# A change to a kernel

A Trainium2 kernel in raw Bass. Each change is traced through the code before it is run; then its result is given, and at the end why.

## The inputs

From the reference program:

~~~python
kernel_name = 'mk_vit_tower_d2_tok_img768_r4_172b73'
~~~

The reference program's inputs, by name, type and shape:

~~~text
x: float32 [128, 3, 64, 64]
L0_tok_ln_gamma: float32 [3840]
L0_tok_ln_beta: float32 [3840]
L0_tok_W: float32 [192, 3840]
L0_tok_b: float32 [192]
L0_attn_w_qkv: float32 [576, 192]
L0_attn_b_qkv: float32 [576]
L0_attn_w_proj: float32 [192, 192]
L0_attn_b_proj: float32 [192]
L0_ffn_gate_w: float32 [192, 4]
L0_ffn_gate_b: float32 [4]
L0_ffn_gate_center: float32 [4]
L0_ffn_w1: float32 [4, 192, 768]
L0_ffn_b1: float32 [4, 768]
L0_ffn_w2: float32 [4, 768, 192]
L0_ffn_b2: float32 [4, 192]
L1_attn_w_key: float32 [512, 192]
L1_attn_w_value: float32 [512, 192]
L1_attn_w_query: float32 [512, 192]
L1_attn_w_gate: float32 [8, 192]
L1_attn_w_out: float32 [192, 512]
L1_ffn_w_fc: float32 [192, 6144]
L1_ffn_w_proj: float32 [6144, 192]
L1_ffn_w_gate: float32 [192, 8]
~~~

## The kernel

This version passes the check below. Parts that the changes do not touch are left out, as marked.

~~~python
from contextlib import ExitStack
import concourse.bass as bass
from concourse import mybir
F32 = mybir.dt.float32
BF16 = mybir.dt.bfloat16
I32 = mybir.dt.int32
I16 = mybir.dt.int16
U32 = mybir.dt.uint32
ALU = mybir.AluOpType
ACT = mybir.ActivationFunctionType
AX = mybir.AxisListType
IMGS, CH, SIDE = 128, 3, 64
PATCH = 16
GRID = SIDE // PATCH
NTOK = GRID * GRID
TOKS = IMGS * NTOK
DIM = 192
# ... lines 18 to 22 left out
HEADS, HD = 12, 16
# ... lines 24 to 28 left out
E0, E1 = 4, 8
HID = 768
HCH = HID // 128
UPW = HID + HID // 2
TILES0 = (TOKS + E0 * 127) // 128
TILES1 = (2 * TOKS + E1 * 127) // 128
NH1, DK1 = 8, 64
C_ID, C_TRI, C_ONE = 0, 128, 256
# ... lines 37 to 43 left out
C_END = C_SEG + E0 * 16 + E1 * 32
# ... lines 45 to 59 left out
def build(nc, x_strips, x_blocks, tok_w, tok_w_un, tok_gb, tok_b, consts, qkv_w, qkv_b, proj_w, proj_b,
          gate0_w, gate0_b, ffn0_a, ffn0_b, ffn0_2, ffn0_b2, lin_q, lin_kT, lin_vT, lin_oT, lin_gT,
          gate1_w, ffn1_a, ffn1_b, ffn1_2, rows0, rows1, made0, made1, out):
    with ExitStack() as ctx:
# ... lines 64 to 66 left out
        def sem(name):
            if name not in sems:
                sems[name] = ctx.enter_context(nc.semaphore(name))
            return sems[name]
        cst = sb("cst", [128, C_END])
        h = sb("h", [128, NTOK, DIM])
        xn = sb("xn", [128, NTOK, DIM])
# ... lines 74 to 77 left out
        def view(off, shape, dt=F32, parts=slice(0, 128)):
            words = 1
            for n in shape:
                words *= n
            if dt in (BF16, I16):
                words //= 2
            v = arena[parts, off:off + words]
            if dt != F32:
                v = v.bitcast(dt)
            if len(shape) == 2:
                v = v.rearrange("p (a b) -> p a b", a=shape[0])
            if len(shape) == 3:
                v = v.rearrange("p (a b c) -> p a b c", a=shape[0], b=shape[1])
            if len(shape) == 4:
                v = v.rearrange("p (a b c d) -> p a b c d", a=shape[0], b=shape[1], c=shape[2])
            return v
        ident = cst[:, C_ID:C_ID + 128]
# ... lines 95 to 133 left out
        F1 = dict(n=1, E=E1, sel=2, tiles=TILES1, rows=K1, w1a=ffn1_a, w1b=ffn1_b, w2=view(0, [E1 * HCH * DIM]),
                  seg=C_SEG + E0 * 16, src=rows1, made=made1)
        F0 = dict(n=0, E=E0, sel=1, tiles=TILES0, rows=K1 + 1, w1a=ffn0_a, w1b=ffn0_b, w2=view(f0_at, [E0 * HCH * DIM]),
                  seg=C_SEG, src=rows0, made=made0)
        b2_all = low.rearrange("p a b -> p (a b)")[:, 512:512 + E0 * DIM]
        up_at = f0_at + E0 * HCH * DIM
        w_up = view(up_at, [6, UPW])
        assert up_at + 6 * UPW <= 33024
        b1_rows = sb("b1_rows", [E0 * HCH, 128])
        b1_all = sb("b1_all", [128, E0 * HCH])
        gate_w0 = [sb("gate0_w0", [128, E0]), sb("gate1_w0", [128, E1])]
        gate_w1 = [sb("gate0_w1", [128, E0]), sb("gate1_w1", [128, E1])]
        gate_c = sb("gate_c", [128, E0])
        gate_neg = [[sb(f"gate{n}_neg{c}", [rows, E]) for c, rows in enumerate((128, K1))] for n, E in enumerate((E0, E1))]
        gate_b = sb("gate_b", [128, E0])
        rt = sb("rt", [128, 1664])
        from_i = sb("from_i", [128, 40], I32)
        to_i = sb("to_i", [128, 40], I32)
        iota_bf = sb("iota_bf", [128, 128], BF16)
        below_bf, ones_bf = sb("below_bf", [128, 128], BF16), sb("ones_bf", [128, 128], BF16)
        te_i = sb("te_i", [1, 4, 40], I32)
        pk = sb("pk", [128, 2, NTOK])
        xnf = xn[:].rearrange("p a b -> p (a b)")
        hT = xnf[:, 2 * HID:4 * HID].rearrange("p (a b) -> p a b", a=2)
        sT = xnf[:, 0:1536].rearrange("p (a b) -> p a b", a=6)
# ... lines 159 to 164 stand in the diff
        wkT0 = view(at, [512]); at += 512
        wkT1 = view(at, [512]); at += 512
        wvT0 = view(at, [512]); at += 512
        wvT1 = view(at, [512]); at += 512
        woT = view(at, [4, DIM]); at += 4 * DIM
        wgT0 = view(at, [8]); at += 8
        wgT1 = view(at, [8]); at += 8
        wgx0 = view(at, [8, 16]); at += 128
        wgx1 = view(at, [8, 16]); at += 128
        k0bd = view(at, [4, 32]); at += 128
        v0bd = view(at, [4, 32]); at += 128
        A0 = view(at, [128]); at += 128
        A1 = view(at, [128]); at += 128
        Bo = view(at, [DIM]); at += DIM
        PT = view(at, [TOKS]); at += TOKS
        ltmp = view(at, [64]); at += 64
        first0 = view(at, [NTOK]); at += NTOK
        first1 = view(at, [NTOK]); at += NTOK
# ... lines 183 to 211 left out
        S = view(12288, [16, HEADS * 16]); S_odd = view(18432, [16, HEADS * 16])
# ... lines 213 to 225 left out
        ps = ctx.enter_context(nc.psum_tensor("ps", [128, 8, 512], F32))
# ... lines 227 to 232 left out
        def o1_of(tq):
            return o1[:, 4 * tq:4 * tq + 4, :].rearrange("p j (h d) -> p h j d", h=HEADS)
        half_ps = [ps[:, b:b + 3, :].rearrange("p a b -> p (a b)") for b in (0, 5)]
        block = ctx.enter_context(nc.Block())
        def sum_ps(name, j):
            return ps[:, SUM_AT[name] + j // 2, DIM * (j % 2):DIM * (j % 2) + DIM]
        def tok_ps(t):
            return sum_ps(f"y{t // GRID}", t % GRID)
        def of_row(x, i):
            return x.rearrange("p (b t) -> p b t", t=NTOK)[:, :, 4 * i:4 * i + 4]
        def of_keys(kk, which, i):
            return kk.rearrange("p x (s a t) -> p x s a t", s=4, a=2)[:, :, which, :, 4 * i:4 * i + 4]
        def of_pairs(ap, odd):
            return ap.rearrange("p (x o a t) -> p x o a t", o=2, a=2, t=ap.shape[1] // IMGS)[:, :, odd]
        def turn_bank(stage, i):
            return 2 * (i % 2) + (2 if stage == 3 else 0)
        def xT1_half(stage, i):
            r = 64 * (i % 2) if stage == 2 else 0
# ... lines 251 to 256 stand in the diff
            return ps[:, 4, at:at + E], ps[0:K1, 4, at + E:at + 2 * E]
        def lg_of(n, E):
            return logit_ps(n)[:, :, 0, :]
        def logit_ps(n):
            banks = (ps[:, 4:8, :].rearrange("p a b -> p (a b)"), ps[:, 1, :])[n]
            return banks.rearrange("p (t r e) -> p t r e", t=NTOK, e=(E0, E1)[n])
        def repeated(ap, width):
            n = ap.shape[1]
            return ap.unsqueeze(1).to_broadcast([ap.shape[0], width // n, n])
        def qk_ps(n, parts):
            return ps[parts, QK_BANKS[n], :]
        @block.sync
        def _(sp):
            def weights_in(b):
                if inner(b):
                    sp.dma_start(w_un[:, 3 * b:3 * b + 3, :], tok_w_un[:, 3 * b:3 * b + 3, :]).then_inc(sem(f"w_in{b}"), 16)
                for P in range(2):
                    k = w_chunk(P, b)
# ... lines 275 to 320 left out
            def rows_out(F):
                for i in range(4):
                    sp.wait_ge(sem("xn_act"), 4 * (1 + F["n"]) + i + 1)
                    sp.dma_start(F["src"].rearrange("(b t) c -> b t c", t=NTOK)[:, 4 * i:4 * i + 4, :],
# ... lines 325 to 338 left out
            def outputs_in(F):
# ... lines 340 to 344 left out
                per = F["sel"] * NTOK // pieces
                for i in range(pieces):
                    r = slice(per * i, per * (i + 1))
                    sp.dma_start(got[n][:, r, :], made[:, r, :]).then_inc(sem(f"back_{i}"), 16)
# ... lines 349 to 354 left out
            for c in range(2):
                sp.wait_ge(sem("h_row"), c + 1)
                sp.dma_start(made0[0:TOKS, :].rearrange("(b t) c -> b t c", t=NTOK)[:, 8 * c:8 * c + 8, :],
                             h[:, 8 * c:8 * c + 8, :]).then_inc(sem("made_set"), 16)
            rows_out(F0)
            up_weights(F0)
            for dst, src in ((wqn, lin_q), (wkT0, lin_kT[0:128]), (wkT1[0:K1], lin_kT[128:DIM]), (wvT0, lin_vT[0:128]),
                             (wvT1[0:K1], lin_vT[128:DIM]), (woT, lin_oT), (wgT0, lin_gT[0:128]), (wgT1[0:K1], lin_gT[128:DIM])):
                sp.dma_start(dst, src).then_inc(sem("lin_in"), 16)
            outputs_in(F0)
            for k in range(6):
                sp.wait_ge(sem("a_ps0"), 2 * (TILES0 - (TILES0 - 1 - k) % 6))
                weights_of(F1, k, HID * k)
            for e in range(0, E1, 2):
                a, b = e * HCH * DIM, (e + 2) * HCH * DIM
                sp.dma_start(F1["w2"][:, a:b], ffn1_2[:, a:b]).then_inc(sem("ffn_in1"), 16)
            rows_out(F1)
            up_weights(F1)
# ... lines 373 to 378 stand in the diff
        def _(pool):
            steps = [0]
            def link(ins):
                steps[0] += 1
                ins.then_inc(sem("pool_step"), 1)
                pool.wait_ge(sem("pool_step"), steps[0])
            pool.memset(xT1[K1:128, :], 1.0).then_inc(sem("pool_set"), 1)
            pool.wait_ge(sem("pool_set"), 1)
            link(pool.memset(wnat[96:128, 5:7, :], 0.0))
            for w in gate_w1:
                pool.memset(w[K1:128], 0.0).then_inc(sem("pool_set"), 1)
            pool.memset(wnat[64:128, 4, :], 0.0).then_inc(sem("pool_set"), 1)
            pool.wait_ge(sem("pool_set"), 4)
            pool.wait_ge(sem("w_row"), 1)
            for n, (P, b) in enumerate(TRIPLES + [(None, 0), (None, 1)]):
                half = slice(3 * (n % 2), 3 * (n % 2) + 3)
                if n < 8:
                    k = w_chunk(P, b)
# ... lines 397 to 434 left out
        def _(act):
            steps = [0]
            def link(ins):
                steps[0] += 1
                ins.then_inc(sem("act_step"), 1)
                act.wait_ge(sem("act_step"), steps[0])
            act.wait_ge(sem("gb_in"), 16)
            for P, b in TRIPLES:
                k = w_chunk(P, b)
                act.wait_ge(sem(f"w_in{b}"), 48 if inner(b) else 32)
                for c in range(k, k + 3):
                    ins = act.activation(wg[:, c, :], w_sh[:, c, :], ACT.Copy, scale=gb[:, c:c + 1])
                ins.then_inc(sem("wg_scaled"), 1)
            for n, (P, b) in enumerate(TRIPLES + [(None, 0), (None, 1)]):
                if n >= 4:
                    act.wait_ge(sem("beta_added"), n - 3)
                for c in range(3):
                    src, col = (w_un[:, 3 * b + c, :], 54 + 3 * b + c) if P is None else (w_sh[:, w_chunk(P, b) + c, :], 30 + w_chunk(P, b) + c)
                    ins = act.activation((prod if n > 1 else sum_b)[:, 3 * (n % 2) + c, :], src, ACT.Copy, scale=gb[:, col:col + 1])
                ins.then_inc(sem("beta_scaled"), 1)
            act.wait_ge(sem("tok_bc_ps"), 1)
            act.activation(tok_bc[:], ps[:, 4:6, 0:DIM], ACT.Copy).then_inc(sem("tok_bc_ready"), 1)
# ... lines 457 to 469 left out
            def turned(n):
                i = TOK_ROWS[n]
                act.wait_ge(sem("xT_ps"), n + 1)
                for x, rws, off in ((xT0, slice(0, 128), 0), (xT1, slice(0, K1), 1)):
                    if n < 3 or off == 0:
                        act.activation(of_row(x[rws], i), ps[rws, TURN_AT[i] + off, :].rearrange("p (j b) -> p b j", j=4),
                                       ACT.Copy).then_inc(sem(f"xT{off}_ready"), 1)
                if n % 2:
                    act.activation(x_high[:, n // 2].rearrange("p (b j) -> p b j", j=4),
                                   ps[0:K1, TURN_AT[i] + 1, :].rearrange("p (j b) -> p b j", j=4), ACT.Copy).then_inc(sem("x_high"), 1)
# ... lines 480 to 484 left out
            for t in range(5):
                ins = act.activation(wnat[:, t, :], wnat[:, t, :], ACT.Copy, scale=stat[:, 80 + t:81 + t])
            ins.then_inc(sem("wfq_ready"), 1)
            act.wait_ge(sem("wT_ps"), 1)
            act.activation(wT0[:, 0:512], ps[:, 6, :], ACT.Copy)
            act.activation(wT0[:, 512:576], ps[:, 7, 0:64], ACT.Copy).then_inc(sem("wT_ready"), 1)
            for half in range(2):
                ins = act.activation(wT1[64 * half:64 * half + 64, 0:384], ps[0:K1, 2, 0:384], ACT.Copy)
            ins.then_inc(sem("wT_ready"), 1)
            act.activation(wT1[0:K1, 384:512], ps[0:K1, 2, 384:512], ACT.Copy)
            act.activation(wT1[0:K1, 512:576], ps[0:K1, 3, 0:64], ACT.Copy).then_inc(sem("wT_ready"), 1)
            def transposed(stage):
                for i in range(4):
                    bank = turn_bank(stage, i)
                    act.wait_ge(sem("xT_ps"), 4 * stage + i + 1)
                    act.activation(xT0[:, 512 * i:512 * i + 512], ps[:, bank, :], ACT.Copy).then_inc(sem("xT0_ready"), 1)
                    act.activation(xT1_half(stage, i), ps[0:K1, bank + 1, :], ACT.Copy).then_inc(sem("xT1_ready"), 1)
# ... lines 502 to 513 left out
            def values(start, end):
                for n in range(12 + start, 12 + end):
                    act.wait_ge(sem("qkv_ps"), n + 1)
                    act.activation(v_sb[:, 2 * (n - 12):2 * (n - 12) + 2, :],
                                   ps[:, V_BANKS[n - 12], 0:2 * DIM].rearrange("p (a b) -> p a b", a=2),
                                   ACT.Copy, scale=0.5).then_inc(sem("v_act"), 1)
            def scores(g):
                act.wait_ge(sem("s_ps"), g + 1)
                src = ps[:, 4 * (g % 2):4 * (g % 2) + 3, :].rearrange("p r (a t c) -> p a t r c", a=2, t=4)
                for odd, (dst, mask) in enumerate(((S, mask_a), (S_odd, mask_b))):
                    ins = act.activation(dst[:, 4 * g:4 * g + 4, :].rearrange("p t (r c) -> p t r c", r=3), src[:, odd], ACT.Copy, scale=mask)
# ... lines 525 to 542 left out
            for c in range(2):
                for x, col in ((0, 69 + 16 + c), (1, 96 + c), (2, 98 + c)):
                    act.activation(wrow[:, c, x, :], ones[0:96, :], ACT.Copy, scale=stat[0:96, col:col + 1])
            act.wait_ge(sem("gate_in"), 96)
            for n in range(2):
                act.activation(gate_neg[n][0][:], gate_w0[n][:], ACT.Copy, scale=-1 / DIM)
                ins = act.activation(gate_neg[n][1][:], gate_w1[n][0:K1], ACT.Copy, scale=-1 / DIM)
# ... lines 550 to 557 left out
            def on_diagonal(j, part):
                act.wait_ge(sem("r_ready"), 1)
                b = part_of[part][1]
                act.activation(vbd[:, b, j, :], v_rows[:, b], ACT.Copy, scale=stat[:, 244 + j:245 + j]).then_inc(sem("v_act"), 1)
            def powers(part):
                act.wait_ge(sem("q_ready"), part + 1)
                act.activation(half_ps[part].bitcast(I32), nq[:, part_of[part][0]], ACT.Copy,
# ... lines 565 to 573 left out
            def thirds(part):
                act.wait_ge(sem("ratio"), part + 1)
                c = part_of[part][0]
                act.activation(Ee[:, c], Ee[:, c].bitcast(I32), ACT.Copy, scale=4 / 3).then_inc(sem("thirds"), 1)
# ... lines 578 to 596 left out
            for n in range(2):
                g0, g1 = gate_ps(n)
                act.activation(gate_w0[n][:], g0, ACT.Copy)
                ins = act.activation(gate_w1[n][0:K1], g1, ACT.Copy)
            ins.then_inc(sem("gate_out"), 1)
            act.wait_ge(sem("o_read"), 1)
            act.activation(o_first, half_ps[0], ACT.Copy).then_inc(sem("o_copied"), 1)
# ... lines 604 to 611 left out
            for tq in range(4):
                act.wait_ge(sem("aqT_ps"), tq + 1)
                act.activation(turned_to(aqT1[0:K1], tq), turned_from(ps[0:K1, 6 + tq % 2, :].bitcast(BF16)[:, 0:512]),
                               ACT.Copy).then_inc(sem("aq_act"), 1)
# ... lines 616 to 620 left out
            def hot_rows(F):
                hot = in_tile(F)
                act.wait_ge(sem("hot"), F["n"] + 1)
                act.activation(hot[:, :, 1, :], hot[:, :, 0, :], ACT.Copy, scale=cst[:, C_P:C_P + 1]).then_inc(sem("hot_rows"), 1)
                act.activation(stat[:, 499:500], cst[:, C_P:C_P + 1], (ACT.Gelu, ACT.Gelu_apprx_tanh)[F["n"]])
            def gelus(F):
                n, N = F["n"], F["tiles"]
                def tile(k, u):
                    at_least(act, sem(f"b_ps{n}"), k - 1)
                    if n == 0:
                        e = act.value_load(te_i[0:1, 3, bass.ds(k, 1)], min_val=0, max_val=(E0 - 1) * HCH)
# ... lines 632 to 652 left out
            gelus(F0)
            transposed(2)
            act.wait_ge(sem("near_xn"), 6)
            for t in range(NTOK // 2):
                ins = act.activation(h[:, t, :], h[:, t, :], ACT.Identity, bias=stat[:, 480 + t:481 + t], scale=stat[:, 448 + t:449 + t])
            ins.then_inc(sem("h_plus"), 1)
            act.wait_ge(sem("lin_ab"), 1)
            def blocks(rws, bank):
                return ps[rws, bank, :].rearrange("p (c s) -> p c s", c=4)[:, :, 0:32]
            act.activation(A0.rearrange("p (c s) -> p c s", c=4), blocks(slice(0, 128), 0), ACT.Copy)
            for n in range(2):
                ins = act.activation(A1[64 * n:64 * n + 64].rearrange("p (c s) -> p c s", c=4), blocks(slice(0, K1), 1), ACT.Copy)
            ins.then_inc(sem("lin_a"), 1)
            act.wait_ge(sem("exp_in"), 1)
            act.activation(stat[:, 501:502], stat[:, 500:501], ACT.Exp, scale=-1.0).then_inc(sem("exp_out"), 1)
            transposed(3)
            act.wait_ge(sem("exp_in"), 2)
            d16 = rt[:, 432:448]
            act.activation(d16, d16, ACT.Exp).then_inc(sem("exp_out"), 1)
# ... lines 672 to 677 stand in the diff
                for _ in range(count):
                    pe.transpose(ps[:, bank, 0:128], ones, ident)
            def transposes(i):
                pe.wait_ge(sem("xn_ready"), i + 1)
                pe.wait_ge(sem("xn_act"), i + 1)
                row = TOK_ROWS[i]
                bank = TURN_AT[row]
                if i == 1:
                    pe.wait_ge(sem("xT0_ready"), 1)
                    pe.wait_ge(sem("xT1_ready"), 1)
                for j in range(4):
                    pe.transpose(ps[:, bank, 128 * j:128 * j + 128], xn[:, 4 * row + j, 0:128], ident)
                for j in range(4):
                    mm = pe.transpose(ps[0:K1, bank + 1, 128 * j:128 * j + 128], xn[:, 4 * row + j, 128:DIM], ident)
                mm.then_inc(sem("xT_ps"), 1)
            def turn_rows(stage, i, ready):
                pe.wait_ge(sem("h_row"), ready)
                if i >= 2:
# ... lines 696 to 698 left out
                for j in range(4):
                    pe.transpose(ps[:, bank, 128 * j:128 * j + 128], h[:, 4 * i + j, 0:128], ident)
                for j in range(4):
                    mm = pe.transpose(ps[0:K1, bank + 1, 128 * j:128 * j + 128], h[:, 4 * i + j, 128:DIM], ident)
                mm.then_inc(sem("xT_ps"), 1)
            def logits(F, i):
# ... lines 705 to 710 left out
                for t in range(4 * i, 4 * i + 4):
                    cols = slice(128 * t, 128 * t + 128)
                    pe.matmul(lg[:, t, :], xT0[:, cols], repeated(gate_w0[n][:], width), start=True, stop=False, skip_group_check=True)
                    mm = pe.matmul(lg[:, t, :], xT1[:, cols], repeated(gate_w1[n][:], width), start=False, stop=True, skip_group_check=True)
                if i == 3:
                    mm.then_inc(sem("lg_ps"), 1)
            def spread(n, bank, turn_bank):
                pe.wait_ge(sem("mm_ready"), n + 1)
                pe.transpose(ps[0:2, turn_bank, 384:512], stat[:, 0:2], ident).then_inc(sem("mmT_ps"), 1)
# ... lines 720 to 725 left out
            def part(name, j, strip, rows, w, b, c):
                left[name, j] -= 1
                mm = pe.matmul(sum_ps(name, j), xs[rows, strip, 2 * j + b, 128 * c:128 * c + 128], w[rows],
                               start=(name, j // 2) not in opened, stop=left[name, j] == 0, skip_group_check=True)
                opened.add((name, j // 2))
                return mm
# ... lines 732 to 745 left out
            def turned_weights(c, kw):
                for t in range(5):
                    nr = 128 if t < 4 else 64
                    o = ps[0:kw.stop - kw.start, 6 - 4 * c + t // 4, 128 * (t % 4):128 * (t % 4) + nr]
                    mm = pe.transpose(o, wnat[0:nr, t, kw], ident[0:nr, 0:nr])
                return mm
            for n, (name, strip, P) in enumerate((("y0", 1, 1), ("y3", 3, 0), ("m2", 2, 2), ("y1", 1, 0), ("y2", 3, 1))):
# ... lines 753 to 760 left out
                for b in COLS:
# ... lines 762 to 779 left out
                    for c, j in columns(b):
                        w = w_row[:, 3 * (b + 1) + c, :] if P == 2 else w_of(P, b, c)
                        mm = part(name, j, strip, slice(0, 128), w, b, c)
                mm.then_inc(sem("tok_ps"), 1)
# ... lines 784 to 794 left out
            def main_rows(n):
# ... lines 796 to 799 left out
                else:
                    for key in (1, 0):
                        for odd in range(2):
                            o = qk_ps(n, slice(64 * odd, 64 * odd + 64))[:, 256 * (1 - key):256 * (1 - key) + 256]
                            pe.matmul(o, wT0[:, 256 + 64 * key:320 + 64 * key], of_pairs(xT0, odd)[:, :, :, 4 * QK_ROWS[g]:4 * QK_ROWS[g] + 4],
                                      start=key == 1, stop=False, skip_group_check=True)
            def left_rows(n):
# ... lines 807 to 813 left out
                else:
                    for key in (1, 0):
                        for m, (rows, x, i) in enumerate(own):
                            for odd in range(2):
                                o = qk_ps(n + m, slice(64 * odd, 64 * odd + 64))[:, 256 * (1 - key):256 * (1 - key) + 256]
                                mm = pe.matmul(o, wT1[rows, 256 + 64 * key:320 + 64 * key], of_pairs(x, odd)[:, :, :, 4 * i:4 * i + 4],
                                               start=False, stop=True, skip_group_check=True)
                            if key == 0:
                                mm.then_inc(sem("qkv_ps"), 1)
# ... lines 823 to 834 left out
            def values(start, end):
                for n in range(start, end):
# ... lines 837 to 840 left out
                    for u in range(2):
# ... lines 842 to 844 left out
                        mm = pe.matmul(o, xT1[0:K1 + 1, cols], wT1[0:K1 + 1, 384:576], start=False, stop=True)
                    mm.then_inc(sem("qkv_ps"), 1)
            def scores(g):
# ... lines 848 to 853 left out
                for tl in range(4):
                    for j in range(4):
                        col = 128 * (4 * g + tl) + 32 * j
                        low, high, own = slice(0, 64), slice(64, 128), slice(64 * (j % 2), 64 * (j % 2) + 64)
                        for r, (rows, q, k) in enumerate(((low, q0, kk0[:, col // 32]), (high, q0, kk0[:, col // 32]), (own, q1, kk1[:, col // 64]))):
                            at = col if r < 2 else col // 64 * 32
                            o = ps[32 * j:32 * j + 32, 4 * (g % 2) + r, :].rearrange("p (a t s m) -> p a t s m", a=2, t=4, s=4)[:, :, tl]
                            mm = pe.matmul(o.rearrange("p a s m -> p s a m"), q[rows, at:at + 32],
                                           k[rows].rearrange("p (s a m) -> p s a m", s=4, a=2), start=True, stop=True, skip_group_check=True)
                mm.then_inc(sem("s_ps"), 1)
# ... lines 864 to 883 left out
            for c in range(2):
                for n, o in enumerate((ps[:, 4, 0:DIM], ps[:, 4, DIM:2 * DIM], ps[:, 3, DIM:2 * DIM])):
                    pe.matmul(o[:, 96 * c:96 * c + 96], wrow[:, c, n, :], ident[0:96, 0:96], start=True, stop=True)
            for n in range(2):
                for x, (o, rows, w) in enumerate(zip(gate_ps(n), (128, K1), (gate_w0[n], gate_w1[n]))):
                    pe.matmul(o, ident[0:rows, 0:rows], w[0:rows], start=True, stop=False, skip_group_check=True)
                    pe.matmul(o, ones[:, 0:rows], gate_neg[n][0][:], start=False, stop=False, skip_group_check=True)
                    pe.matmul(o, ones[0:K1, 0:rows], gate_neg[n][1][:], start=False, stop=True, skip_group_check=True)
            pe.transpose(ps[:, 4, 400:400 + E0 * HCH], b1_rows[:], ident[0:E0 * HCH, 0:E0 * HCH]).then_inc(sem("wp_ps"), 1)
            pe.wait_ge(sem("v_act"), 8)
            for tq in range(4):
# ... lines 895 to 897 left out
                for hd in range(HEADS):
                    for tt in range(4):
                        T = 4 * tq + tt
                        mm = pe.matmul(o[32 * tt:32 * tt + 32, 64 * hd:64 * hd + 64], wTr[:, T * HEADS + hd, :],
                                       vbd[:, T * HEADS + hd].rearrange("p j d -> p (j d)"), start=True, stop=True, skip_group_check=True)
                mm.then_inc(sem("o_ps"), 1)
# ... lines 904 to 908 left out
            for tq in range(4):
# ... lines 910 to 915 left out
                for j in range(4):
                    mm = pe.transpose(psb[6 + tq % 2][0:K1, 128 * j:128 * j + 128], aq[:, 4 * tq + j, 128:DIM], identb)
                mm.then_inc(sem("aqT_ps"), 1)
# ... lines 919 to 922 left out
            a0 = aqT0.rearrange("p (b t) -> p b t", t=NTOK)
            a1 = aqT1[0:K1 + 3].rearrange("p (b t) -> p b t", t=NTOK)
            for t in range(NTOK):
                o = ps[:, t // 2, DIM * (t % 2):DIM * (t % 2) + DIM]
                pe.matmul(o, a0[:, :, t], wpT0[:], start=True, stop=False)
                mm = pe.matmul(o, a1[:, :, t], wpT1[:], start=False, stop=True)
                if t % 2:
                    mm.then_inc(sem("p_ps"), 1)
            spread(2, 6, 7)
            def router(F):
# ... lines 933 to 939 left out
                keep_clock((14, 28)[n], 3)
                pe.wait_ge(sem("hot"), n + 1)
                pe.wait_ge(sem("hot_rows"), n + 1)
                for c in range(16 * F["sel"]):
                    if c % 4 == 0:
                        pe.wait_ge(sem("placed"), 4 * n + c // 4 + 1)
                    mm = pe.matmul(ps[:, 7, 0:2 * F["tiles"]], place[:, c, :], in_tile(F)[:, c].rearrange("p a k -> p (a k)"),
                                   start=(c == 0), stop=(c == 16 * F["sel"] - 1))
                mm.then_inc(sem("inverse_ps"), 1)
            def experts(F):
                n, N, rows = F["n"], F["tiles"], F["rows"]
                def turn(k, u, j):
                    pe.wait_ge(sem(f"sx_in{u}"), 16 * (j + in_first(n, u, 6)) + 16)
                    at_least(pe, sem(f"x_out{n}"), k)
                    pe.transpose(ps[:, 0, 0:128], sx[:, u, 0:128], ident)
                    pe.transpose(ps[0:K1, 0, 128:256], sx[:, u, 128:DIM], ident).then_inc(sem(f"x_ps{n}"), 1)
                def up(k, u, j):
# ... lines 957 to 959 left out
                    for c in range(HCH):
                        pe.matmul(ps[:, up_bank(u, c // 3), 128 * (c % 3):128 * (c % 3) + 128], w_up[:, u, 128 * c:128 * c + 128],
                                  sT[:, u, 0:128], start=(c % 3 == 0), stop=False, skip_group_check=True)
                def rest(u):
                    for c in range(3):
                        cols = slice(128 * c, 128 * c + 128)
                        w = w_up[:, u, HID + 128 * c:HID + 128 * c + 128]
                        m0 = pe.matmul(ps[:, up_bank(u, 0), cols], w[0:64], sT[0:64, u, 128:256], start=False, stop=True,
                                       skip_group_check=True)
                        m1 = pe.matmul(ps[:, up_bank(u, 1), cols], w[64:128], sT[64:128, u, 128:256], start=False, stop=True,
                                       skip_group_check=True)
                    m0.then_inc(sem(f"a_ps{n}"), 1)
                    m1.then_inc(sem(f"a_ps{n}"), 1)
                def expert_of(k):
                    return pe.value_load(te_i[0:1, 1, bass.ds(k, 1)], min_val=0, max_val=(F["E"] - 1) * HCH * DIM)
                def down(k, u, e2):
                    last = isinstance(k, int) and k >= N - 2
                    pe.wait_ge(sem(f"g_out{n}"), k + 1)
                    at_least(pe, sem(f"y_out{n}"), k - last)
                    for c in range(HCH):
                        mm = pe.matmul(ps[:, result_bank(k, N), 0:DIM], hT[:, u % 2, 128 * c:128 * c + 128], F["w2"][:, bass.ds(e2 + DIM * c, DIM)],
                                       start=(c == 0), stop=(c == HCH - 1))
                    mm.then_inc(sem(f"b_ps{n}"), 1)
# ... lines 983 to 1004 left out
                keep_clock(28, 3)
# ... lines 1006 to 1010 left out
                pe.wait_ge(sem(f"ffn_in{n}"), 32 if n == 0 else 16 * E1 // 2)
# ... lines 1012 to 1016 left out
            keep_clock(18)
# ... lines 1018 to 1027 left out
            last = TILES0 - 1
            pe.wait_ge(sem(f"y_st0{last % 3}"), 16 * (last // 3 + 1))
            keep_clock(16)
            for i in range(4):
                pe.wait_ge(sem(f"back_{i}"), 16)
                turn_rows(2, i, 2)
            keep_clock(18)
            pe.wait_ge(sem("near_xn"), 6)
            pe.matmul(ps[:, 6, 384:416], ones[0:1, :], stat[0:1, 464:496], start=True, stop=True).then_inc(sem("first_ps"), 1)
            pe.wait_ge(sem("xT0_ready"), 12)
            pe.wait_ge(sem("xT1_ready"), 12)
            pe.wait_ge(sem("lin_in"), 128)
            pe.wait_ge(sem("lin_set"), 1)
            pe.wait_ge(sem("first_x"), 1)
            for bank, w0, w1 in ((4, wkT0, wkT1), (5, wvT0, wvT1)):
                for c in range(4):
                    o = ps[:, bank, 128 * c:128 * c + 128].rearrange("p (r t) -> p r t", t=NTOK)
                    pe.matmul(o, w0[:, 128 * c:128 * c + 128], repeated(first0, 128), start=True, stop=False)
                    mm = pe.matmul(o, w1[:, 128 * c:128 * c + 128], repeated(first1, 128), start=False, stop=True)
                mm.then_inc(sem("lin_kv"), 1)
            o = ps[:, 6, 0:128].rearrange("p (r t) -> p r t", t=NTOK)
# ... lines 1049 to 1061 stand in the diff
            pe.wait_ge(sem("lin_a"), 1)
            for half in range(2):
                for n in range(2):
                    tb = 2 * half + n
                    pe.matmul(ps[:, 2 + tb, :], A0, xT0[:, 512 * tb:512 * tb + 512], start=True, stop=False)
                for n in range(2):
                    tb, rws = 2 * half + n, slice(64 * n, 64 * n + 64)
                    pe.matmul(ps[:, 2 + tb, :], A1[rws], xT1[rws, 512 * tb:512 * tb + 512], start=False,
                              stop=True).then_inc(sem("lin_s"), 1)
            def out_products(i):
                pe.wait_ge(sem("lin_p"), i + 1)
                for t in range(4 * i, 4 * i + 4):
                    if t >= 6 and t % 2 == 0:
# ... lines 1075 to 1081 stand in the diff
            out_products(2)
            pe.wait_ge(sem("lin_p"), 4)
            turn_rows(3, 1, 6)
            out_products(3)
            logits(F1, 0)
            turn_rows(3, 2, 8)
            turn_rows(3, 3, 10)
            logits(F1, 1)
            logits(F1, 2)
# ... lines 1091 to 1096 stand in the diff
            def link(ins):
                steps[0] += 1
                ins.then_inc(sem("dve_step"), 1)
                dve.wait_ge(sem("dve_step"), steps[0])
            def rsqrt(y, v, a, b):
                link(dve.tensor_scalar(a.bitcast(U32), v.bitcast(U32), 1, None, ALU.logical_shift_right))
                link(dve.tensor_scalar(y.bitcast(I32), a.bitcast(I32), -1.0, float(0x5F3759DF), ALU.mult, ALU.add))
                for _ in range(3):
                    link(dve.scalar_tensor_tensor(a, y, -0.5, y, ALU.mult, ALU.mult))
                    link(dve.tensor_tensor(b, a, v, ALU.mult))
                    link(dve.scalar_tensor_tensor(y, b, 1.5, y, ALU.add, ALU.mult))
            def layer_norm(i, rows=1):
                n = 4 * rows
                at = 16 if rows == 1 else 288
                st = stat[:, at:at + 6 * n].rearrange("p (a b) -> p a b", a=n)
                mv = stat[:, at + 6 * n:at + 8 * n].rearrange("p (a b) -> p a b", a=n)
                for j in range(n):
                    ins = dve.bn_stats(st[:, j], h[:, 4 * i + j, :])
# ... lines 1115 to 1129 left out
            st = stat[:, 288:384].rearrange("p (a b) -> p a b", a=NTOK)
# ... lines 1131 to 1134 left out
            def layer_norms(ins):
                mv = stat[:, 384:416].rearrange("p (a b) -> p a b", a=NTOK)
# ... lines 1137 to 1139 left out
                for t in range(NTOK):
# ... lines 1141 to 1228 left out
            def projection_rows():
# ... lines 1230 to 1234 left out
                link(dve.tensor_copy(identb_sb[:], ident))
# ... lines 1236 to 1275 left out
            for r in (1, 2):
                for j in range(GRID):
                    t = 4 * r + j
                    ins = dve.scalar_tensor_tensor(h[:, t, :], sum_ps("m2", j), y[:, t:t + 1], h[:, t, :], ALU.mult, ALU.add)
# ... lines 1280 to 1282 left out
            def left_over(g):
# ... lines 1284 to 1288 left out
                dve.tensor_scalar(q1.rearrange("p (x a t) -> p x a t", a=2, t=NTOK)[:, :, :, 4 * i:4 * i + 4], halves[:, 1], qk_b[:, 2:3],
# ... lines 1290 to 1324 left out
            def level_scalars(n, tops, cols, bank, turn_bank, meanwhile=None):
# ... lines 1326 to 1332 left out
                dve.tensor_scalar(stat[0:2, 4:6], ident[0:2, 0:2], stat[0:2, 2:3], None, ALU.mult).then_inc(sem("mm_diag"), 1)
# ... lines 1334 to 1428 left out
            def projection_copies():
# ... lines 1430 to 1433 left out
                dve.tensor_copy(b1_all[:], ps[:, 4, 400:400 + E0 * HCH])
# ... lines 1435 to 1478 left out
            def choose(oh, p, most, ge, idx, E):
                iota = cst[:, C_IOTA:C_IOTA + E].unsqueeze(1).to_broadcast([128, NTOK, E])
                link(dve.tensor_reduce(most, p, AX.X, ALU.max))
                link(dve.tensor_tensor(ge, p, most.unsqueeze(2).to_broadcast([128, NTOK, E]), ALU.is_ge))
                link(dve.scalar_tensor_tensor(ge, ge, -8.0, iota, ALU.mult, ALU.add))
                link(dve.tensor_reduce(idx, ge, AX.X, ALU.min))
                return dve.scalar_tensor_tensor(oh, iota, 8.0, idx.unsqueeze(2).to_broadcast([128, NTOK, E]),
                                                ALU.subtract, ALU.is_equal)
            def route(F):
# ... lines 1488 to 1498 left out
                if n == 0:
                    link(dve.tensor_tensor(lg, lg_of(n, E), stat[:, 464:480].unsqueeze(2).to_broadcast([128, NTOK, E]), ALU.mult))
                    link(dve.tensor_tensor(lg, lg, gate_b[:].unsqueeze(1).to_broadcast([128, NTOK, E]), ALU.add))
# ... lines 1502 to 1557 left out
                if n == 0:
                    dve.tensor_scalar(te_i[0:1, 2, 0:N], rt[0:1, 1600:1600 + N], float(DIM), None, ALU.mult)
                    dve.tensor_scalar(te_i[0:1, 3, 0:N], rt[0:1, 1600:1600 + N], float(HCH), None, ALU.mult)
                dve.tensor_scalar(te_i[0:1, 1, 0:N], rt[0:1, 1600:1600 + N], float(HCH * DIM), None,
# ... lines 1562 to 1566 left out
                if n:
                    dve.wait_ge(sem("exp_out"), 2)
                    link(dve.tensor_scalar(c16, d16, 1.0, None, ALU.add))
                    link(dve.reciprocal(pk[:, 0, :], c16))
                    dve.tensor_tensor(pk[:, 1, :], d16, pk[:, 0, :], ALU.mult)
            def copies(F):
# ... lines 1573 to 1578 left out
                    dve.tensor_copy(sT[64:128, u, 128:256], ps[0:64, 0, 128:256]).then_inc(sem(f"x_out{n}"), 1)
                def result(k, u, j):
                    if n == 0:
                        e = dve.value_load(te_i[0:1, 2, bass.ds(k, 1)], min_val=0, max_val=(E0 - 1) * DIM)
                    dve.wait_ge(sem(f"b_ps{n}"), k + 1)
                    at_least(dve, sem(f"y_st{n}{u % 3}"), 32 * j + 16 * (u // 3))
                    if n == 0:
                        ins = dve.tensor_tensor(yo[:, u % 3], ps[:, result_bank(k, N), 0:DIM], b2_all[:, bass.ds(e, DIM)], ALU.add)
                    else:
                        ins = dve.tensor_copy(yo[:, u % 3], ps[:, result_bank(k, N), 0:DIM])
                    ins.then_inc(sem(f"y_out{n}"), 1)
                def step(k, u, j):
                    for b in range(3):
                        if not isinstance(k, int) or k + 3 + b < N:
                            turned(k + 3 + b, (u + 3 + b) % 6)
                        result(k + b, u + b, j)
                if n == 0:
                    dve.wait_ge(sem("ffn_in0"), 32)
                dve.wait_ge(sem(f"tiles_ready{n}"), 1)
# ... lines 1598 to 1603 stand in the diff
            layer_norms(ins)
            dve.wait_ge(sem("near_xn"), 5)
            route(F0)
            copies(F0)
            dve.wait_ge(sem("lin_in"), 128)
            dve.memset(k0bd, 0.0)
            dve.memset(v0bd, 0.0)
            dve.tensor_copy(wgx0, wgT0.unsqueeze(2).to_broadcast([128, 8, 16]))
            for w in (wkT1, wvT1, wgx1, first1):
                dve.memset(w[K1:128], 0.0)
            dve.tensor_copy(wgx1[0:K1], wgT1[0:K1].unsqueeze(2).to_broadcast([K1, 8, 16]))
            mean = ltmp[:, 16:20]
            link(dve.tensor_reduce(mean, wqn, AX.X, ALU.add))
            link(dve.tensor_scalar(mean, mean, -1 / DIM, None, ALU.mult))
            dve.tensor_tensor(wqn, wqn, mean.unsqueeze(2).to_broadcast([128, 4, DIM]), ALU.add).then_inc(sem("lin_set"), 1)
            for i in range(4):
                dve.wait_ge(sem(f"back_{i}"), 16)
                ins = ln_stats(4 * i, 4 * i + 4)
            layer_norms(ins)
            def plus_normed(start, end):
                for t in range(start, end):
                    ins = dve.tensor_scalar(h[:, t, :], h[:, t, :], stat[:, 448 + t:449 + t], stat[:, 480 + t:481 + t], ALU.mult, ALU.add)
                ins.then_inc(sem("h_plus"), 1)
            dve.wait_ge(sem("xT0_ready"), 12)
            dve.wait_ge(sem("xT1_ready"), 12)
            dve.wait_ge(sem("first_ps"), 1)
            fy, fm = ps[:, 6, 384:400], ps[:, 6, 400:416]
            dve.tensor_tensor(first0, xT0[:, 0::128], fy, ALU.mult)
            for n in range(2):
                r = slice(64 * n, 64 * n + 64)
                def odd(x):
                    return x.rearrange("p (m n j) -> p m n j", m=2, n=2)[:, :, n, :]
                ins = dve.tensor_tensor(odd(first1[0:K1]), odd(xT1[r, 0::128]), odd(fy[r]), ALU.mult)
            link(ins)
            dve.tensor_tensor(first0, first0, fm, ALU.add)
            dve.tensor_tensor(first1[0:K1], first1[0:K1], fm[0:K1], ALU.add).then_inc(sem("first_x"), 1)
            dve.wait_ge(sem("near_xn"), 6)
            plus_normed(8, 12)
            dve.wait_ge(sem("lin_set"), 1)
            for n, bd in enumerate((k0bd, v0bd)):
                dve.wait_ge(sem("lin_kv"), n + 1)
# ... lines 1645 to 1651 stand in the diff
            plus_normed(12, 16)
            dve.wait_ge(sem("exp_out"), 1)
            link(dve.tensor_scalar(stat[:, 502:503], stat[:, 501:502], 1.0, None, ALU.add))
            link(dve.reciprocal(stat[:, 503:504], stat[:, 502:503]))
            dve.wait_ge(sem("lin_ab"), 2)
            link(dve.tensor_scalar(Bo, ps[:, 7, 0:DIM], stat[:, 503:504], None, ALU.mult))
            for tb in range(4):
                dve.wait_ge(sem("lin_s"), tb + 1)
                dec = cst[:, C_DEC + 4 * tb:C_DEC + 4 * tb + 4].unsqueeze(2).to_broadcast([128, 4, 128])
                dve.tensor_tensor(PT[:, 512 * tb:512 * tb + 512].rearrange("p (t b) -> p t b", t=4),
# ... lines 1662 to 1668 stand in the diff
                if b:
                    dve.wait_ge(sem("h_row"), 2 + b)
                    ln_stats(2 * b - 2, 2 * b)
            dve.wait_ge(sem("h_row"), 10)
            layer_norms(ln_stats(14, 16))
            dve.wait_ge(sem("near_xn"), 7)
            route(F1)
# ... lines 1676 to 1686 stand in the diff
    c = np.zeros((128, C_END), np.float32)
    p = np.arange(128)
    c[:, C_ID:C_ID + 128] = np.eye(128)
    c[:, C_TRI:C_TRI + 128] = p[:, None] < p[None, :]
    c[:, C_ONE:C_ONE + 128] = 1
    c[:, C_PA] = p // 16 % 2 == 0
    c[:, C_PB] = p // 16 % 2 == 1
    c[:, C_KE] = (p // 16 % 2 == 0) * HD ** -0.5
    c[:, C_KO] = (p // 16 % 2 == 1) * HD ** -0.5
    s, t = p[:, None] % NTOK, np.arange(NTOK)[None, :]
    c[:, C_DEC:C_DEC + NTOK] = np.where(s < t, 0.1 * 0.95 ** np.maximum(t - 1 - s, 0), 0)
    c[:, C_SEL:C_SEL + NTOK] = s == t
    c[:, C_IOTA:C_IOTA + 8] = np.arange(8)
    c[:, C_TILE:C_TILE + 40] = np.arange(40)
    c[:, C_P] = p
    c[:, C_P + 1] = TOKS + 1 + p
    c[:, C_P + 2] = 2 * TOKS + 1 + p
    c[:, C_IOTA128:C_IOTA128 + 128] = p[None, :]
    seg = np.ones((E0 * 16 + E1 * 32,))
# ... lines 1706 to 1709 left out
def lay_out(inputs):
# ... lines 1711 to 1742 left out
    d["ffn0_2"] = a["L0_ffn_w2"].reshape(E0, HCH, 128, DIM).transpose(2, 0, 1, 3).reshape(128, -1)
# ... lines 1744 to 1749 left out
    up = a["L1_ffn_w_fc"].reshape(DIM, HID, E1).transpose(0, 2, 1).reshape(DIM, E1 * HID)
    d["ffn1_a"], d["ffn1_b"] = up[:128], up[128:]
    d["ffn1_2"] = a["L1_ffn_w_proj"].reshape(HCH, 128, DIM, E1).transpose(1, 3, 0, 2).reshape(128, -1)
    return {k: np.ascontiguousarray(v) for k, v in d.items()}
def kernel(**inputs):
# ... lines 1755 to 1759 left out
    args["out"] = nc.dram_tensor("out", (IMGS, NTOK, DIM), F32, kind="ExternalOutput").ap()
    for n, tiles in enumerate((TILES0, TILES1)):
        args[f"rows{n}"] = nc.dram_tensor(f"rows{n}", (TOKS, DIM), F32).ap()
# ... lines 1763 to 1766 left out
~~~

## The check

Each version is built for the chip and then run in the instruction-level simulator with its race detector on. The run must end, and the outputs must be finite and agree with the reference within bounds. A version can fail by a data race, a semaphore race, a deadlock, NaN or inf, wrong values, a read of memory that it has not written, or a refusal by the build. The simulator fills memory that was never written with NaN and refuses most reads of bytes that still belong to an earlier tile.

## Change 1, to the kernel above

~~~diff
--- before.py
+++ after.py
@@ -159,6 +159,7 @@
         sx = xT0[:, 0:6 * DIM].rearrange("p (a b) -> p a b", a=6)
         yo = xT0[:, 6 * DIM:9 * DIM].rearrange("p (a b) -> p a b", a=3)
         got = [h[:], view(0, [2 * NTOK, DIM])]
+        shares = view(E1 * HCH * DIM, [NTOK, 128])
         place = xT0[:].bitcast(BF16).rearrange("p (c r) -> p c r", r=128)
         at = E1 * HCH * DIM
         wqn = view(at, [4, DIM]); at += 4 * DIM
@@ -251,6 +252,8 @@
             return xT1[r:r + K1, 512 * i:512 * i + 512]
         def lin_ps(t):
             return ps[:, (6, 7, 0)[t // 2 % 3], DIM * (t % 2):DIM * (t % 2) + DIM]
+        def sum_of(i):
+            return ps[:, (i + 1) % 8, 0:DIM]
         def gate_ps(n):
             at = 432 + 16 * n
             E = (E0, E1)[n]
@@ -373,6 +376,7 @@
             outputs_in(F1)
             for i, (a, b) in enumerate(STORES):
                 sp.wait_ge(sem("h_final"), b // 2)
+                sp.wait_ge(sem("h_plus"), 3 + b // 2)
                 sp.dma_start(out[:, a:b, :], h[:, a:b, :]).then_inc(sem("out_done"), 16)
             sp.wait_ge(sem("out_done"), 16 * len(STORES))
         @block.gpsimd
@@ -672,6 +676,9 @@
             all_norms(1)
             hot_rows(F1)
             gelus(F1)
+            for i in range(8):
+                act.wait_ge(sem("sum_ps"), 8 + i + 1)
+                act.activation(h[:, 2 * i + 1, :], sum_of(i), ACT.Copy).then_inc(sem("h_plus"), 1)
         @block.tensor
         def _(pe):
             def keep_clock(count, bank=7):
@@ -1049,13 +1056,13 @@
             pe.matmul(o, wgx0.rearrange("p a b -> p (a b)"), repeated(first0, 128), start=True, stop=False)
             pe.matmul(o, wgx1.rearrange("p a b -> p (a b)"), repeated(first1, 128), start=False,
                       stop=True).then_inc(sem("lin_kv"), 1)
-            pe.wait_ge(sem("lin_bd"), 1)
+            pe.wait_ge(sem("diagonals"), 1)
             for cols, rws, bank in ((slice(0, 128), slice(0, 128), 0), (slice(128, DIM), slice(0, K1), 1)):
                 for c in range(4):
                     mm = pe.matmul(ps[rws, bank, 128 * c:128 * c + 128].rearrange("p (r s) -> p r s", s=32), wqn[:, c, cols],
                                    repeated(k0bd[:, c, :], 128), start=True, stop=True, skip_group_check=True)
             mm.then_inc(sem("lin_ab"), 1)
-            pe.wait_ge(sem("lin_bd"), 2)
+            pe.wait_ge(sem("diagonals"), 2)
             for c in range(4):
                 mm = pe.matmul(ps[32 * c:32 * c + 32, 7, 0:DIM], v0bd[:, c, :], woT[:, c, :], start=True, stop=True)
             mm.then_inc(sem("lin_ab"), 1)
@@ -1075,7 +1082,7 @@
                         pe.wait_ge(sem("h_row"), 2 + t // 2 - 2)
                     mm = pe.matmul(lin_ps(t), PT[:, 128 * t:128 * t + 128], Bo, start=True, stop=True)
                     if t % 2:
-                        mm.then_inc(sem("lin_o"), 1)
+                        mm.then_inc(sem("sum_ps"), 1)
             out_products(0)
             out_products(1)
             turn_rows(3, 0, 4)
@@ -1091,6 +1098,19 @@
             logits(F1, 3)
             router(F1)
             experts(F1)
+            pe.wait_ge(sem("diagonals"), 3)
+            last = TILES1 - 1
+            for i in range(8):
+                if i == 6:
+                    pe.wait_ge(sem(f"y_st1{last % 3}"), 16 * (last // 3 + 1))
+                    keep_clock(20, 0)
+                pe.matmul(sum_of(i), ident, h[:, 2 * i + 1, :], start=True, stop=False, skip_group_check=True)
+            for i in range(8):
+                pe.wait_ge(sem(f"back_{i}"), 32 if i < 4 else 16)
+                for s in range(2):
+                    mm = pe.matmul(sum_of(i), shares[:, 2 * i + s, :], got[1][:, 2 * (2 * i + 1) + s, :], start=False, stop=(s == 1),
+                                   skip_group_check=True)
+                mm.then_inc(sem("sum_ps"), 1)
         @block.vector
         def _(dve):
             steps = [0]
@@ -1598,6 +1618,10 @@
                 dve.wait_ge(sem(f"rows_out{n}"), 64)
                 for k in range(3):
                     turned(k, k)
+                if n:
+                    for i in range(NTOK):
+                        ins = dve.tensor_scalar(shares[:, i, :], ident, pk[:, i % 2, i - i % 2 + 1:i - i % 2 + 2], None, ALU.mult)
+                    ins.then_inc(sem("diagonals"), 1)
                 triples_of(dve, N, step)
                 if N % 3:
                     result(N - 1, (N - 1) % 6, (N - 1) // 6)
@@ -1645,7 +1669,7 @@
                 for half in range(2):
                     r = slice(64 * half, 64 * half + 64)
                     ins = dve.tensor_copy(bd[r, :, 16 * half:16 * half + 16], ps[r, 4 + n, :].rearrange("p (c s) -> p c s", c=4)[:, :, 0:16])
-                ins.then_inc(sem("lin_bd"), 1)
+                ins.then_inc(sem("diagonals"), 1)
             dve.wait_ge(sem("lin_kv"), 3)
             link(dve.tensor_tensor(ltmp[:, 0:16], ps[:, 6, 0:16], cst[:, C_SEL:C_SEL + 16], ALU.mult))
             dve.tensor_reduce(stat[:, 500:501], ltmp[:, 0:16], AX.X, ALU.add).then_inc(sem("exp_in"), 1)
@@ -1662,7 +1686,7 @@
                                   ps[:, 2 + tb, :].rearrange("p (t b) -> p t b", t=4), dec, ALU.mult).then_inc(sem("lin_p"), 1)
             dve.wait_ge(sem("h_plus"), 3)
             for b in range(8):
-                dve.wait_ge(sem("lin_o"), b + 1)
+                dve.wait_ge(sem("sum_ps"), b + 1)
                 for t in range(2 * b, 2 * b + 2):
                     ins = dve.scalar_tensor_tensor(h[:, t, :], lin_ps(t), stat[:, 464 + t:465 + t], h[:, t, :], ALU.mult, ALU.add)
                 ins.then_inc(sem("h_row"), 1)
@@ -1676,11 +1700,9 @@
             copies(F1)
             for i in range(8):
                 dve.wait_ge(sem(f"back_{i}"), 32 if i < 4 else 16)
-                for s in range(2):
-                    for t in range(2 * i, 2 * i + 2):
-                        ins = dve.scalar_tensor_tensor(h[:, t, :], got[1][:, 2 * t + s, :], pk[:, s, t:t + 1], h[:, t, :], ALU.mult, ALU.add)
-                    if s == 0:
-                        link(ins)
+                t = 2 * i
+                link(dve.scalar_tensor_tensor(h[:, t, :], got[1][:, 2 * t, :], pk[:, 0, t:t + 1], h[:, t, :], ALU.mult, ALU.add))
+                ins = dve.scalar_tensor_tensor(h[:, t, :], got[1][:, 2 * t + 1, :], pk[:, 1, t:t + 1], h[:, t, :], ALU.mult, ALU.add)
                 ins.then_inc(sem("h_final"), 1)
 def constants():
     import numpy as np
~~~

### Trace

1. The diff, in order.
- `shares = view(E1 * HCH * DIM, [NTOK, 128])`: arena words 9216 to 11264.
- `sum_of(i)`: bank (i+1)%8, 192 columns, so banks 1..7 and then 0.
- SP: each store also waits `h_plus` for 3 + b//2.
- ACT: after `gelus(F1)`, eight copies of `sum_of(i)` into odd rows of `h`, each waiting `sum_ps` 9..16 and incrementing `h_plus`.
- PE: `lin_bd` becomes `diagonals`, `lin_o` becomes `sum_ps`; after `experts(F1)`, 8 identity matmuls, then 16 diagonal matmuls.
- DVE: 16 diagonals into `shares` inside `copies(F1)`; the renames; the final loop now handles even rows only.

2. Which bytes does `shares` take, and who used them? `at = E1 * HCH * DIM` = 9216 also. `wqn` takes 768 words (to 9984), `wkT0` to 10496, `wkT1` to 11008, `wvT0` to 11520. So `shares` covers the first three and half of `wvT0`. `F1["w2"]` ends at 9216 and `got[1]` at 6144, so neither touches it. The readers of the linear weights are PE matmuls ending in `lin_kv` and `lin_ab`. DVE waits `lin_kv` 3 and `lin_ab` 2 long before `copies(F1)`, so the overwrite comes after the reads. `w_up` holds F0 weights while the `lin_in` loads land, so the passing layout has to keep the two apart; `f0_at` itself is not printed. If F1's `in_tile` lay there (not printed), its last PE read precedes `inverse_ps`, on which the row gather depends.

3. Is `pk` complete when the diagonals read it? `pk[:, 0, :]` is linked; `dve.tensor_tensor(pk[:, 1, :], d16, pk[:, 0, :], ALU.mult)` is not. The Trainium skill warns in its VectorE text that a same-engine read after write without a semaphore can see stale data, a pointer scalar included. Between the two stand `turned(0)`, `turned(1)`, `turned(2)`. Each ends by raising `x_out1`. PE's `turn(1)` does `at_least(pe, sem("x_out1"), 1)` before its transposes raise `x_ps1` again. DVE's `turned(1)` consumes those transposes; its wait is among the omitted lines. That wait follows a semaphore raised by a DVE instruction queued after the `pk` write, on an engine the skill calls strict FIFO. There are also several intervening DVE ops, which the skill measured to be enough. The read is ordered.

4. Indices of the diagonals. i=0: s=0, token 1. i=1: s=1, token 1. i=6: s=0, token 7. i=15: s=1, `pk[:, 1, 15:16]`. PE uses `shares[:, 2*i+s]` for token 2i+1: i=3 uses 6 and 7, token 7; i=7 uses 14 and 15, token 15. The moving row is `got[1][:, 2*(2i+1)+s]`: for i=7, rows 30 and 31. The old formula was `2*t+s`, which agrees. A diagonal is symmetric, so lhsT.T @ rhs scales each partition by its weight. The identity matmul adds `h`. All operands are fp32 in SBUF and the output is 192 fp32 columns, within one bank.

5. Accumulation. `start=True` occurs once per bank, on eight distinct banks; both later matmuls use `start=False`. Could `keep_clock(20, 0)` clear a live group? It runs at i=6, before bank 7 (i=6) and bank 0 (i=7) are started, while banks 1..6 hold the open groups. Clearing is per bank, so nothing open is lost.

6. Are the banks free when PE starts? The first six matmuls write banks 1..6 directly after the last `down`. That `down` waited `g_out1` ≥ 39, so ACT has finished reading every up product. Might `result_bank` lie in 1..6, with DVE still reading it? `result_bank` and `up_bank` are not printed. The `last` relaxation lets k=38 begin with only y_out ≥ 37, so the final two results use two different banks. Bank 0 is also used by `turn`, and bank 7 is what `keep_clock` uses by default. The added wait stands exactly before banks 7 and 0, which fits results there, but the printed lines do not prove it. This is a remaining risk, not a fault shown.

7. The wait itself: TILES1 = (4096+1016)//128 = 39, `last` = 38, slot 2, 16*(38//3+1) = 208. Slot 2 stores tiles 2, 5, ..., 38: 13 stores, 208. So it is met, and only after DVE wrote tile 38's `yo`, hence after its PSUM read; tile 37 came earlier on DVE. No cycle arises: those stores need nothing from the new PE code.

8. Reads of `h` and `got[1]` by PE. `turn_rows(3, 3, 10)` waited `h_row` 10 on PE, which covers all rows after the linear layer. DVE's final writes go to even rows 2i; PE reads and ACT writes odd rows 2i+1. ACT writes row 2i+1 only after `sum_ps` 9+i, raised by the last matmul of group i, which follows the identity read of that row. `back_i` is waited for 32 (i<4) or 16 by PE as by DVE. With DVE's unchanged waits on 8 pieces, a piece is 4 rows, 4i..4i+3, holding tokens 2i and 2i+1. The load over `w2` depends on stores of results, so on PE's finished `down`.

9. Bank conflicts at the end: ACT reads bank i+1 after its group's last matmul, while PE is on later banks; DVE reads no PSUM in its final loop. i=0 reads bank 1, i=4 bank 5, i=7 bank 0, and none is rewritten.

10. Semaphore counts. `sum_ps`: 8 PE increments, DVE waits 1..8; then 8 more after PE waited `diagonals` 3, which DVE raises later than those waits. `diagonals`: two early increments, PE waits 1 and 2 before `lin_ab`, and DVE waits `lin_ab` 2 before the third. `h_plus`: ACT 1 and DVE 2 give 3; DVE's wait for 3 precedes everything that lets ACT raise it to 4. SP's 3+b//2 means b//2 odd rows done. No printed line reuses the semaphore names; the Python function `sum_ps` is a separate thing.

11. The removed DVE block. Odd rows no longer pass through DVE, and `h_final` still rises 8 times. The even pair keeps `link` between its two accumulations. Stores wait on both halves, so no output row goes out half-made.

12. Weighing: no printed line gives a fault. The riskiest new accesses are the bank 1..6 matmuls after `experts(F1)`, closed for ACT by the `g_out1` wait in `down` and for banks 7 and 0 by the `y_st1` wait; the unprinted `result_bank` leaves a small chance of a data race. The unlinked `pk[:, 1, :]` is covered by the `x_out1` handshake. The forecast is a pass.

Verdict before the run: it passes the check (chance of passing: 83 in 100).

### Result

The version passed the check. It also gave the right result on a Trainium2 chip.

## Why change 1 passed

A near version failed with a data race:

~~~text
PsumBankConflict: PSUM bank conflict (core 0): PE WRITE(ps) and the earlier Activation READ(ps) both use PSUM bank 1, partitions 0-31, and nothing orders them: the earlier instruction is Activation instruction #430 and engine PE is only synchronized with Activation instructions through #429.
Prior Instruction I-3082 : ACT Activation wait:S[sum_ps]>=1 out=[dt.float32@h_set+192:[[3072, 128], [1, 192]]] in=[dt.float32@ps_set+512:[[4096, 128], [1, 192]], 0, 1, 0] func=ActivationFunctionType.Copy  update:S[h_summed]++1
[cut]
~~~

From that version to this one (the hunks that bear on the fault; 8 others are left out):

~~~diff
--- before.py
+++ after.py
@@ -254,5 +254,5 @@
             return ps[:, (6, 7, 0)[t // 2 % 3], DIM * (t % 2):DIM * (t % 2) + DIM]
         def sum_of(i):
-            return ps[:, 1 + i // 2, DIM * (i % 2):DIM * (i % 2) + DIM]
+            return ps[:, (i + 1) % 8, 0:DIM]
         def gate_ps(n):
             at = 432 + 16 * n
@@ -678,6 +678,6 @@
             gelus(F1)
             for i in range(8):
-                act.wait_ge(sem("sum_ps"), i + 1)
-                act.activation(h[:, 2 * i + 1, :], sum_of(i), ACT.Copy).then_inc(sem("h_summed"), 1)
+                act.wait_ge(sem("sum_ps"), 8 + i + 1)
+                act.activation(h[:, 2 * i + 1, :], sum_of(i), ACT.Copy).then_inc(sem("h_plus"), 1)
         @block.tensor
         def _(pe):
@@ -1099,10 +1099,11 @@
             router(F1)
             experts(F1)
-            pe.wait_ge(sem("shares"), 1)
+            pe.wait_ge(sem("diagonals"), 3)
+            last = TILES1 - 1
             for i in range(8):
-                pe.matmul(sum_of(i), ident, h[:, 2 * i + 1, :], start=(i % 2 == 0), stop=False, skip_group_check=True)
-            last = TILES1 - 1
-            pe.wait_ge(sem(f"y_st1{last % 3}"), 16 * (last // 3 + 1))
-            keep_clock(24, 5)
+                if i == 6:
+                    pe.wait_ge(sem(f"y_st1{last % 3}"), 16 * (last // 3 + 1))
+                    keep_clock(20, 0)
+                pe.matmul(sum_of(i), ident, h[:, 2 * i + 1, :], start=True, stop=False, skip_group_check=True)
             for i in range(8):
                 pe.wait_ge(sem(f"back_{i}"), 32 if i < 4 else 16)
~~~

The place most open to breakage is the last pair of loops. PE adds the diagonal products for sum i+1 while ACT copies sum i out of PSUM, and PE waits only for `back_{i}`, never for ACT's copy. What keeps this right is `return ps[:, (i + 1) % 8, 0:DIM]`: the eight sums take banks 1 to 7 and then 0, one each, so the bank that ACT reads after its group's last matmul is not written again.

The near version used `1 + i // 2`, two sums per bank. Its message names the ACT copy from `ps_set+512` (bank 1, columns 0 to 191) into `h_set+192`, which is sum 0 into row 1. The PE write is not named; likely it is a diagonal matmul of sum 1, in bank 1 at columns 192 to 383, since it follows `sum_ps` for sum 0 and waits for no ACT copy.

The columns are disjoint, but the deciding rule, in the PSUM skill page and the message alike, goes by bank and 32-partition quadrant. With a bank per sum, `start=True` on every identity matmul is also sound, and the `y_st1` wait stands before banks 7 and 0.

The trace in hindsight. The forecast was right. Step 9 decides it, in one line: each bank is read after its group and "none is rewritten". Step 12 ranks another access as riskiest.

Step 2 is false in "The readers of the linear weights are PE matmuls": DVE also reads `wqn`, in `dve.tensor_reduce(mean, wqn, AX.X, ALU.add)` and in the unlinked `dve.tensor_tensor(wqn, wqn, ...)` two lines later, earlier on DVE's own queue. Step 10 is false in "PE waits 1 and 2 before `lin_ab`": the wait for 2 stands between its two increments.

Steps 3, 6 and 8 rest partly on left-out lines: DVE's wait in `turned`, `result_bank`, `up_bank`, the `outputs_in` waits. The pass settles the doubt about `result_bank` for this check.

To carry over. When PE accumulates several sums that another engine drains as they finish, check that no later PE write falls in the same PSUM bank and quadrant as a copy that PE does not wait for, even at disjoint columns.
